# A change to a kernel

A Trainium2 kernel in raw Bass. Each change is traced through the code before it is run; then its result is given, and at the end why.

## The inputs

From the reference program:

~~~python
kernel_name = 'mk_vit_tower_d1_tok_img2048_r4_a6f3b7'
~~~

The reference program's inputs, by name, type and shape:

~~~text
x: float32 [16, 192, 64, 2]
L0_tok_log_dt: float32 [192]
L0_tok_B_ri: float32 [192, 64, 2]
L0_tok_inv_A_real: float32 [192, 64]
L0_tok_A_imag: float32 [192, 64]
L0_attn_weight_qkv: float32 [3072, 512]
L0_attn_weight_proj: float32 [512, 2048]
L0_ffn_router_weight: float32 [64, 512]
L0_ffn_router_bias: float32 [64]
L0_ffn_expert_bias: float32 [64, 512]
~~~

## The kernel

This version passes the check below. Parts that the changes do not touch are left out, as marked.

~~~python
from contextlib import ExitStack
import numpy as np
import concourse.bass as bass
from concourse import mybir
F32 = mybir.dt.float32
F16 = mybir.dt.float16
I32 = mybir.dt.int32
ALU = mybir.AluOpType
ACT = mybir.ActivationFunctionType
AX_X = mybir.AxisListType.X
RMAX = bass.bass_isa.ReduceOp.max
P = 128
BATCH, SEQ, MODES = 16, 192, 64
HID = 512
NKV, QPG, D = 4, 4, 128
NH = NKV * QPG
GROUP = QPG + 2
KT = HID // P
PAIRS = BATCH // 2
PT = 2 * SEQ
TT = PT // P
S0, S1 = P, SEQ - P
EXPERTS, TOP_K = 64, 8
EPS = 1e-5
NK_, NA, NJ = 16, HID // P, 8
NKA = NK_ + NA
NTAB = NKA + NJ
TAB_H = 32
CH = 8
CPG, NCH = TAB_H // CH, SEQ // CH
STORE_H = 16
BANK_H = 4
HHALF = SEQ // 2
X_SCALE = 2.0 ** 10
W_SCALE = 2.0 ** 14
QKV_STORE = 2.0 ** 9
P_SCALE = 2.0 ** 14
QKV_EVAC = QKV_STORE / (X_SCALE * W_SCALE)
OUT_EVAC = 1.0 / P_SCALE
NORM_FLOOR = 2.0 ** -60
MASKED = -1e30
ROUND = 1.5 * 2.0 ** 23
TWO_PI = 6.283185
# ... lines 44 to 47 left out
C_L = C_M1 + SEQ
C_OFF = C_L + NTAB
C_HALF = C_OFF + NTAB
C_ONE = C_HALF + 3
NCONST = C_ONE + 1
# ... lines 53 to 65 left out
RING = 5
def padded(g, prev, nxt):
    return prev and nxt and g < NKV - 1
# ... lines 69 to 89 left out
def body_tasks(prev, nxt):
    return [t for g in range(NKV) for t in slot_tasks(g, prev, nxt)]
TASKS = {
# ... lines 93 to 98 left out
SEGMENTS = list(TASKS)
ON_SCALAR = ("A", "V", "T", "D", "XX")
INDEX = {seg: {t: i for i, t in enumerate(ts)} for seg, ts in TASKS.items()}
SCALAR_INDEX = {seg: {t: i for i, t in enumerate([t for t in ts if t[0] in ON_SCALAR])} for seg, ts in TASKS.items()}
class Where:
    def __init__(self, seg, p):
        self.seg, self.p = seg, p
        self.prev = seg in ("mid", "last")
        self.next = seg in ("first", "mid")
class Signal:
    def __init__(self, sem, lead=0, first=0, mid=0, last=0, tail=0):
        self.sem = sem
        self.n = dict(lead=lead, first=first, mid=mid, last=last, tail=tail)
    def at(self, w, k):
        n, i = self.n, SEGMENTS.index(w.seg)
        before = sum(n[s] * (PAIRS - 2 if s == "mid" else 1) for s in SEGMENTS[:i])
        if w.seg != "mid":
            return before + k
        return w.p * n["mid"] + (before - n["mid"] + k)
def count(f):
    return {seg: f(seg) for seg in SEGMENTS}
def await_(eng, signal, w, k):
    v = signal.at(w, k)
    if not (isinstance(v, int) and v <= 0):
        eng.wait_ge(signal.sem, v)
def await_apart(eng, signal, w, k, spare):
    await_(eng, signal, w, k)
    if not isinstance(w.p, int):
        eng.sem_inc(spare, 1)
def vit_tower(nc, x, log_dt, b_ri, inv_a_real, a_imag, w_qkv, w_proj, r_weight, r_bias, e_bias, const, out):
    with ExitStack() as ctx:
        def sb(name, shape, dt=F32, c=ctx):
            return c.enter_context(nc.sbuf_tensor(name, shape, dt))
        def sem(name):
            return ctx.enter_context(nc.semaphore(name))
        h_dram = nc.dram_tensor("h_tokens", (BATCH * SEQ, HID), F32, kind="Internal").ap()
        out_rows = out.rearrange("c s l -> (c s) l")
        bank = [ctx.enter_context(nc.psum_tensor(f"bank{i}", [P, 512], F32)) for i in range(8)]
# ... lines 137 to 148 left out
        alpha, beta = wsc[:, 8:9], wsc[:, 10:11]
        one = ExitStack()
        G = sb("G", [P, 2, BATCH, SEQ], c=one)
        ht = sb("ht", [P, 2, STORE_H, P], c=one)
        x_a = ht[0:HHALF, :, :, :].rearrange("p i h b -> p (i h b)").rearrange("p (c s d m) -> p c s d m", c=BATCH // 2, s=2, d=2)
        phase_t = sb("phase_t", [P, TAB_H, NTAB], c=one)
        decay_t = sb("decay_t", [P, TAB_H, NTAB], c=one)
        sin_t = sb("sin_t", [P, 2, TAB_H, NTAB], c=one)
        cos_t = sb("cos_t", [P, 2, TAB_H, NTAB], c=one)
        pf_i = sb("pf_i", [P, 2, TAB_H, NA], c=one)
        pg = sb("pg", [P, 4, TAB_H, NA], c=one)
        ur = sb("ur", [P, SEQ], c=one)
        re = sb("re", [P, SEQ], c=one)
        fr = sb("fr", [P, SEQ], c=one)
        fi = sb("fi", [P, SEQ], c=one)
        junk = sb("junk", [P, 1024], F16, c=one)
        r_in = sb("r_in", [EXPERTS, HID], c=one)
        par = ExitStack()
        x_b = sb("x_b", [HHALF, BATCH // 2, 2, 2, 2 * MODES], c=par)
        par_in = sb("par_in", [HHALF, 2, 2, 2, MODES], c=par)
        b_in = sb("b_in", [HHALF, 2, 2, 2 * MODES], c=par)
        el = sb("el", [P, 2, SEQ], c=par)
        ev = sb("ev", [P, 4, 2, SEQ], c=par)
        pw = sb("pw", [P, 15, SEQ], c=par)
        bw = sb("bw", [P, 8, SEQ], c=par)
        par.close()
        QA = sb("QA", [P, 2, CH, NJ, NK_], c=one)
        QB = sb("QB", [P, 2, CH, NJ, NK_], c=one)
        CP = sb("CP", [P, 2, CH, NA, BATCH], c=one)
        CB = sb("CB", [P, 2, CH, NA, BATCH], c=one)
        one.close()
        results, weights = bank[0:3], bank[3:5]
        cos_j = bank[5][:, :].rearrange("p (i h j) -> p i h j", i=2, h=TAB_H)
        pf_r = bank[6][:, 0:2 * TAB_H * NA].rearrange("p (i h a) -> p i h a", i=2, h=TAB_H)
        CA = bank[7][:, :].rearrange("p (h a c) -> p h a c", h=CH, a=NA)
        H = sb("H", [P, TT, HID])
# ... lines 185 to 192 left out
        V = sb("V", [P, 2, TT, NKV * D], F16)
# ... lines 194 to 217 left out
        exps_made, norm_in, a_inverse, b_over_a, exp_less_one = (
            sem(s) for s in ("exps_made", "norm_in", "a_inverse", "b_over_a", "exp_less_one"))
        b_made = sem("b_made")
        decay_arg, decay, phase = sem("decay_arg"), sem("decay"), sem("phase")
        sines, cosines, sin_made, cos_made = (sem(s) for s in ("sines", "cosines", "sin_made", "cos_made"))
        cb_made, qb_made, cp_made = sem("cb_made"), sem("qb_made"), sem("cp_made")
# ... lines 224 to 253 left out
        LEAD, FIRST, LAST, TAIL = Where("lead", 0), Where("first", 0), Where("last", PAIRS - 1), Where("tail", PAIRS)
        def banks_of(w, g, b2, r2):
            return 1 + (b2 == 1 and r2 == 1 and padded(g, w.prev, w.next))
        def bodies(eng, lead, body, tail):
            lead(LEAD)
            body(FIRST)
            with eng.Fori(1, PAIRS - 1) as p:
                body(Where("mid", p))
            body(LAST)
            tail(TAIL)
        NG = NCH // CPG
        GT = 2 + BATCH
        W_TASKS = [("q", j) for j in range(NKV * GROUP)] + [("p", j, e) for j in range(KT) for e in range(0, NH, 4)]
        SQ_EACH, ROOTS = 3, 7
        NORM_MAX = ROOTS + 1
        W_FROM, W_EACH = ROOTS + 2, 3
        ARGS, SINES, SQUARED, POWERS = 0, 1, 2, 3
        BEHIND = 1
        def w_tasks(c):
            n = len(W_TASKS)
            return range(min(n, max(0, c - W_FROM) * W_EACH), min(n, max(0, c + 1 - W_FROM) * W_EACH))
        def head_pieces(part, j):
            if j < QPG:
                first = qT[:, part, :, j * S0:(j + 1) * S0]
                rest = qT[:, part, :, QPG * S0 + j * S1:QPG * S0 + (j + 1) * S1]
            else:
                first, rest = kT[:, part, :, 0:S0], kT[:, part, :, S0:SEQ]
            return [(first, lambda b: b[:, 0:2 * S0].rearrange("p (b s) -> p b s", b=2)),
                    (rest, lambda b: b[:, 2 * S0:PT].rearrange("p (b s) -> p b s", b=2))]
        def token_pieces(part, j):
            def piece(at, start, n):
                return (xT[:, part, :, at:at + n], lambda b: b[:, :].rearrange("p (k s) -> p k s", k=KT)[:, :, start:start + n])
            if j == 0:
                return [piece(0, 0, P)]
            if j == 1:
                return [piece(2 * S0, 0, S1), piece(S0, S1, P - S1)]
            return [piece(S0 + P - S1, 0, S1), piece(2 * S0 + S1, S1, S1)]
        def probs_out(part, i):
            if i < 2:
                return PT0[:, part, i, :, 0:S0]
            if i == 2:
                return PT0[:, part].rearrange("p b h s -> p (b h) s")[:, :, S0:SEQ]
            return PT1[:, part, :, :]
        def probs_in(b, i):
            if i < 2:
                return b[:, :].rearrange("p (h s) -> p h s", h=QPG)
            if i == 2:
                return b[:, :].rearrange("p (h s) -> p h s", h=2 * QPG)
            return b[:, 0:2 * P].rearrange("p (h s) -> p h s", h=QPG)
        def in_table(c):
            return c // CPG % 2, slice(CH * (c % CPG), CH * (c % CPG + 1))
        def j_of(t):
            return t.unsqueeze(3).broadcast_to([P, CH, NJ, NK_])
        def k_of(t):
            return t.unsqueeze(2).broadcast_to([P, CH, NJ, NK_])
        def g_of(r, c):
            return G[:, r, :, CH * c:CH * (c + 1)].rearrange("p c h -> p h c").unsqueeze(2).broadcast_to([P, CH, NA, BATCH])
        def a_of(t):
            return t.unsqueeze(3).broadcast_to([P, CH, NA, BATCH])
        def by_channel(v, g, n):
            return v[:, TAB_H * g:TAB_H * (g + 1)].unsqueeze(2).broadcast_to([P, TAB_H, n])
        def by_column(c0):
            return cst[:, c0:c0 + NTAB].unsqueeze(1).broadcast_to([P, TAB_H, NTAB])
        @block.sync
# ... lines 318 to 341 left out
            def load_h(w, q):
                sp.dma_start(H[:, :, :], h_dram[bass.ds(q * PT, PT), :].rearrange("(t p) l -> p t l", p=P)).then_inc(h_in.sem, 16)
            def lead(w):
                for i in range(2):
                    sp.wait_ge(ht_stored[i], 16 * NA * (SEQ // STORE_H // 2))
                load_h(w, 0)
            def body(w):
                if w.next:
                    await_(sp, xn_ready, w, 0)
                    load_h(w, w.p + 1)
                if w.prev:
                    await_(sp, acc_free, w, TT)
                sp.dma_start(Hr[:, :, :], h_dram[bass.ds(w.p * PT, PT), :].rearrange("(t p) l -> p t l", p=P)).then_inc(hr_in.sem, 16)
                if w.prev:
                    store_out(w, w.p - 1)
            def store_out(w, q):
                await_(sp, out_ready, w, 1)
                sp.dma_start(out_rows[bass.ds(q * PT, PT), :].rearrange("(t p) l -> p t l", p=P),
                             z[:, :, :]).then_inc(out_stored.sem, 16)
            def tail(w):
                store_out(w, PAIRS - 1)
                await_(sp, out_stored, w, 16)
            bodies(sp, lead, body, tail)
        @block.tensor
        def _(pe):
            pe.wait_ge(const_in, 16)
            na, nb = [0], [0]
            def bank_a():
                if na[0] >= len(results):
                    pe.wait_ge(a_free, na[0] - len(results) + 1)
                na[0] += 1
                return results[(na[0] - 1) % len(results)]
            def bank_b():
                if nb[0] >= len(weights):
                    pe.wait_ge(b_free, nb[0] - len(weights) + 1)
                nb[0] += 1
                return weights[(nb[0] - 1) % len(weights)]
# ... lines 379 to 431 left out
            def take(w, task):
                i = INDEX[w.seg][task]
                await_(pe, free, w, i + 1 - RING)
                return ring_bank[(ring_start(w) + i) % RING]
            def ready(w, task):
                await_(pe, free, w, INDEX[w.seg][task] + 1)
            def split_product(b, pairs_, rhs_of, lhs_of, last=True):
                n = len(pairs_)
                for i, t in enumerate(pairs_):
                    for c, (l, r) in enumerate(((0, 0), (0, 1), (1, 0))):
                        mm = pe.matmul(b, lhs_of(t, l), rhs_of(t, r), start=(i == 0 and c == 0),
                                       stop=(last and i == n - 1 and c == 2))
                return mm
            def xx(w):
                for j in range(TT):
                    await_(pe, xn_ready, w, j + 1)
                    b = take(w, ("XX", j))
                    for k in range(KT):
                        mm = pe.transpose(b[:, k * P:(k + 1) * P], xn[:, j, k * P:(k + 1) * P], ident)
                    mm.then_inc(full.sem, 1)
            def project(w, u, x_task):
                if x_task is not None:
                    ready(*x_task)
                for j in range(QPG + 1):
                    b = take(w, ("A", u, j))
                    row = GROUP * (u % NKV) + j
                    split_product(b[:, 0:PT], range(KT), lambda t, r: xT[:, r, t, :],
                                  lambda t, l: wq[:, row, l, t, :]).then_inc(full.sem, 1)
            def values(w):
                for t in range(TT):
                    b = take(w, ("V", t))
                    split_product(b[:, :], range(KT), lambda k, r: wq[:, QPG + 1::GROUP, r, k, :],
                                  lambda k, l: xT[:, l, k, t * P:(t + 1) * P]).then_inc(full.sem, 1)
# ... lines 465 to 495 left out
            def turn_z(w):
                for j in range(TT):
                    await_(pe, z_ready, w, j + 1)
                    b = take(w, ("Z", j))
                    for k in range(KT):
                        mm = pe.transpose(b[:, k * P:(k + 1) * P], z[:, j, k * P:(k + 1) * P], ident)
                    mm.then_inc(full.sem, 1)
            def logits(w):
                ready(w, ("Z", TT - 1))
                b = take(w, ("LG",))
                for j in range(TT):
                    for k in range(KT):
                        mm = pe.matmul(b[:, j * EXPERTS:(j + 1) * EXPERTS], zT[:, j, k, :], rwT[:, k, :],
                                       start=(k == 0), stop=(k == KT - 1))
                mm.then_inc(full.sem, 1)
            def turn_weights(w):
                b = take(w, ("WT",))
                await_apart(pe, w_ready, w, 1, pe_passed)
                for j in range(TT):
                    mm = pe.transpose(b[0:EXPERTS, j * P:(j + 1) * P], lg[:, 0, j, :], ident)
                mm.then_inc(full.sem, 1)
            def experts(w):
                ready(w, ("WT",))
                for j in range(TT):
                    b = take(w, ("EB", j))
                    pe.matmul(b[:, :], wT[:, j, :], eb[:, :], start=True, stop=True).then_inc(full.sem, 1)
            def lead(w):
                xx(w)
                project(w, 0, (w, ("XX", TT - 1)))
            def body(w):
                for g in range(NKV):
                    if g == 0:
                        if w.seg == "first":
                            await_(pe, free, LEAD, INDEX["lead"][("A", 0, QPG)] + 1)
                        elif w.seg == "mid":
                            await_(pe, free, w, INDEX["mid"][("A", NKV, QPG)] + 1 - len(TASKS["mid"]))
                        else:
                            await_(pe, free, w, INDEX["mid"][("A", NKV, QPG)] + 1 - len(TASKS["mid"]))
                    else:
                        ready(w, ("A", g, QPG))
# ... lines 536 to 540 left out
                    if g == 0 and w.prev:
                        await_(pe, free, w, INDEX["mid"][("D", NKV - 1, 1, 1)] + 1 - len(TASKS["mid"]))
                    if g > 0 or w.prev:
                        output_group(w, (g - 1) % NKV, (0, 1) if g > 0 else (0,))
# ... lines 545 to 572 left out
            def output_group(w, g, tiles):
                if g < NKV - 1:
                    ready(w, ("D", g, 1, 1))
                for j in tiles:
                    if g == 0 and w.prev:
                        await_(pe, acc_free, w, j + 1)
                    for h in range(QPG):
                        for c, (l, r) in enumerate(((0, 0), (0, 1), (1, 0))):
                            mm = pe.matmul(acc[j][:, :], oT[:, l, h, j * P:(j + 1) * P], wp[:, :, g * QPG + h, r, :],
                                           start=(g == 0 and h == 0 and c == 0), stop=(g == NKV - 1 and h == QPG - 1 and c == 2))
                    if g == NKV - 1:
                        mm.then_inc(acc_full.sem, 1)
            def tail(w):
                await_(pe, free, LAST, INDEX["last"][("D", NKV - 1, 1, 1)] + 1)
                output_group(w, NKV - 1, range(TT))
                turn_z(w)
                logits(w)
                turn_weights(w)
                experts(w)
            bodies(pe, lead, body, tail)
        @block.scalar
        def _(act):
            na = [0]
            def bank_a():
                na[0] += 1
                act.wait_ge(a_full, na[0])
                return results[(na[0] - 1) % len(results)]
            def cp(out_, in_):
                return act.activation(out_, in_, ACT.Copy)
            b = bank_a()
            cp(pw[:, 0, :], b[:, 0:SEQ])
            cp(el[:, 1, :], b[:, SEQ:2 * SEQ]).then_inc(a_free, 1)
            b = bank_a()
            cp(pw[:, 1:3, :], b[:, 0:2 * SEQ].rearrange("p (k h) -> p k h", k=2)).then_inc(a_free, 1)
            def moduli(g):
                act.wait_ge(decay_arg, g + 1)
                act.activation(decay_t[:, :, :], decay_t[:, :, :], ACT.Exp).then_inc(decay, 1)
            def sine_values(g):
                i = g % 2
                if g >= 2:
                    act.wait_ge(qb_made, CPG * (g - 1))
                    act.wait_ge(cp_made, CPG * (g - 1))
                act.wait_ge(phase, g + 1)
                act.activation(cos_t[:, i], phase_t[:, :, :], ACT.Sin, scale=TWO_PI / 2).then_inc(act1, 1)
                act.activation(sin_t[:, i, :, 0:NKA], phase_t[:, :, 0:NKA], ACT.Sin, scale=TWO_PI)
                act.activation(sin_t[:, i, :, NKA:], phase_t[:, :, NKA:], ACT.Sin, scale=-TWO_PI).then_inc(sines, 1)
            def cosine_values(g):
                i = g % 2
                act.wait_ge(act1, 2 * g + 1)
                act.activation(cos_t[:, i], cos_t[:, i], ACT.Square).then_inc(act1, 1)
                act.wait_ge(act1, 2 * g + 2)
                act.activation(cos_t[:, i], cos_t[:, i], ACT.Identity, scale=-2.0, bias=cst[:, C_ONE:C_ONE + 1]).then_inc(cosines, 1)
            for c in range(0, BATCH, 2):
                for r in range(2):
# ... lines 627 to 629 left out
            act.wait_ge(trig_in, 1)
            act.activation(pw[:, 6, :], re[:, :], ACT.Tanh, scale=0.5).then_inc(trig, 1)
            act.activation(pw[:, 7, :], pw[:, 5, :], ACT.Sin, scale=TWO_PI).then_inc(trig, 1)
            act.activation(pw[:, 8, :], pw[:, 5, :], ACT.Sin, scale=TWO_PI / 2).then_inc(trig, 1)
            moduli(0)
            sine_values(0)
# ... lines 636 to 638 left out
            n_sq = [0]
            def square(n):
                for i in range(n_sq[0], min(20, n_sq[0] + n)):
                    if i == 0:
                        act.wait_ge(wq_loaded, 16)
                    if i == 12:
                        act.wait_ge(wp_loaded, 16)
                    src = wq_flat[:, i * 1024:(i + 1) * 1024] if i < 12 else wp_flat[:, (i - 12) * 1024:(i - 11) * 1024]
                    if i:
                        act.wait_ge(squares, i)
                    act.activation(junk[:, :], src, ACT.Square, scale=2.0 ** -7, accum_out=sq[:, i:i + 1]).then_inc(squares, 1)
                n_sq[0] += n
            def table_part(c):
                g = c // CPG + 1
                if g < NG:
                    if c % CPG == ARGS:
                        moduli(g)
                    if c % CPG == SINES:
                        sine_values(g)
                    if c % CPG == SQUARED:
                        cosine_values(g)
            for c in range(BEHIND):
                table_part(c)
            for c in range(NCH):
                table_part(c + BEHIND)
                if c < ROOTS:
                    square(SQ_EACH)
                if c == ROOTS:
                    act.wait_ge(norms, 1)
                    act.activation(wsc[:, 2:4], wsc[:, 0:2], ACT.Sqrt, scale=2.0 ** 14).then_inc(roots, 1)
                store, h0 = divmod(CH * c, STORE_H)
                if h0 == 0 and store >= 2:
                    act.wait_ge(ht_stored[store % 2], 16 * NA * (store // 2))
                for h in range(h0, h0 + CH, BANK_H):
# ... lines 673 to 675 left out
                    for t in w_tasks(c)[:1] if h == h0 else w_tasks(c)[1:]:
# ... lines 677 to 682 left out
                        else:
                            hi = wp[:, W_TASKS[t][1], W_TASKS[t][2]:W_TASKS[t][2] + 4, 0, :]
                        act.activation(hi, src, ACT.Copy, scale=s_q if W_TASKS[t][0] == "q" else s_p).then_inc(b_hi, 1)
            act.preload_act_table(ACT.Exp)
            def copy_part(w, task, pieces, scale=1.0):
                i = INDEX[w.seg][task]
                await_(act, full, w, i + 1)
                b = ring_bank[(ring_start(w) + i) % RING]
                for out_, in_of in pieces:
                    ins = act.activation(out_, in_of(b), ACT.Copy, scale=scale)
                ins.then_inc(part_hi.sem, 1)
            def project(w, u):
                for j in range(QPG + 1):
                    copy_part(w, ("A", u, j), head_pieces(0, j), QKV_EVAC)
            def xx(w):
                for j in range(TT):
                    copy_part(w, ("XX", j), token_pieces(0, j), X_SCALE)
            def lead(w):
                xx(w)
                project(w, 0)
            def router_exp(w):
                await_(act, lg_in, w, 1)
                act.activation(lg[:, 1], lg[:, 0], ACT.Exp).then_inc(lg_exp.sem, 1)
            def body(w):
                for g in range(NKV):
# ... lines 708 to 731 left out
        def _(pool):
            npool = [0]
            def own(ins):
                npool[0] += 1
                ins.then_inc(pool1, 1)
                pool.wait_ge(pool1, npool[0])
            def decay_args(g):
                if g:
                    pool.wait_ge(sin_made, g)
                    pool.wait_ge(cos_made, g)
                pool.tensor_tensor(decay_t[:, :, :], by_channel(re, g, NTAB), by_column(C_L), ALU.mult).then_inc(decay_arg, 1)
            def table(g):
                i = g % 2
                pool.wait_ge(decay, g + 1)
                pool.wait_ge(sines, g + 1)
                own(pool.tensor_tensor(sin_t[:, i], sin_t[:, i], decay_t[:, :, :], ALU.mult))
                pool.tensor_tensor(pg[:, 2], sin_t[:, i, :, NK_:NKA], by_channel(fr, g, NA), ALU.mult).then_inc(sin_made, 1)
                pool.wait_ge(cos_made, g + 1)
                own(pool.tensor_tensor(pg[:, 3], cos_t[:, i, :, NK_:NKA], by_channel(fi, g, NA), ALU.mult))
                pool.wait_ge(sin_made, g + 1)
                own(pool.tensor_tensor(pf_i[:, i], pg[:, 2], pg[:, 3], ALU.add))
            pool.wait_ge(const_in, 16)
            pool.wait_ge(exps_made, 1)
            pool.wait_ge(a_free, 2)
            a_im, b_re, b_im = (pw[:, i, :] for i in range(3))
            a_re = ev[:, 2, 1, :]
            pool.tensor_tensor(bw[:, 4, :], a_re, a_re, ALU.mult)
            own(pool.tensor_tensor(bw[:, 5, :], a_im, a_im, ALU.mult))
            pool.tensor_tensor(bw[:, 0, :], bw[:, 4, :], bw[:, 5, :], ALU.add).then_inc(norm_in, 1)
            pool.tensor_tensor(bw[:, 2, :], b_im, a_im, ALU.mult)
            own(pool.tensor_tensor(bw[:, 3, :], b_re, a_re, ALU.mult))
            own(pool.tensor_tensor(bw[:, 6, :], bw[:, 2, :], bw[:, 3, :], ALU.subtract))
            pool.tensor_tensor(bw[:, 4, :], b_re, a_im, ALU.mult)
            own(pool.tensor_tensor(bw[:, 5, :], b_im, a_re, ALU.mult))
            own(pool.tensor_tensor(bw[:, 7, :], bw[:, 4, :], bw[:, 5, :], ALU.add))
            pool.wait_ge(trig_in, 1)
            decay_args(0)
            pool.wait_ge(a_inverse, 1)
            pool.tensor_tensor(bw[:, 2, :], bw[:, 6, :], bw[:, 1, :], ALU.mult)
            own(pool.tensor_tensor(bw[:, 3, :], bw[:, 7, :], bw[:, 1, :], ALU.mult))
            pool.sem_inc(b_over_a, 1)
            pool.wait_ge(exp_less_one, 1)
            pool.tensor_tensor(bw[:, 4, :], pw[:, 14, :], bw[:, 2, :], ALU.mult)
            own(pool.tensor_tensor(bw[:, 5, :], pw[:, 13, :], bw[:, 3, :], ALU.mult))
            pool.tensor_tensor(fi[:, :], bw[:, 4, :], bw[:, 5, :], ALU.subtract).then_inc(b_made, 1)
            pool.wait_ge(b_made, 2)
            table(0)
            for c in range(NCH):
                g = c // CPG
                if c % CPG == ARGS and g + 1 < NG:
                    decay_args(g + 1)
                if c % CPG == POWERS and g + 1 < NG:
                    table(g + 1)
                if c == NORM_MAX:
                    pool.wait_ge(roots, 1)
                    pool.partition_all_reduce(wsc[:, 4:6], wsc[:, 2:4], P, RMAX).then_inc(norm_max, 1)
                i, hs = in_table(c)
                if c == 0:
                    pool.wait_ge(a_free, GT)
                if c >= 2:
                    pool.wait_ge(cp_made, c - 1)
                    pool.wait_ge(a_full, GT + CH // BANK_H * (c - 1))
                pool.tensor_tensor(CB[:, c % 2], g_of(1, c), a_of(pf_i[:, i, hs]), ALU.mult).then_inc(cb_made, 1)
                pool.tensor_tensor(QB[:, c % 2], j_of(sin_t[:, i, hs, NKA:]), k_of(sin_t[:, i, hs, 0:NK_]), ALU.mult).then_inc(qb_made, 1)
            def normalise(w, g):
                for b2 in range(2):
                    await_(pool, recips, w, 2 * g + b2 + 1)
                    pool.tensor_tensor(P0[:, b2], P0[:, b2], rec[:, b2, 0:QPG].unsqueeze(2).broadcast_to([P, QPG, S0]), ALU.mult)
                    r1 = rec[:, b2, QPG:6].unsqueeze(2)
                    pool.tensor_tensor(P1[:, :, b2, 0:S0], P1[:, :, b2, 0:S0], r1.broadcast_to([P, 2, S0]), ALU.mult)
                    pool.tensor_tensor(P2[:, :, b2], P1[:, :, b2, S0:SEQ], r1.broadcast_to([P, 2, S1]), ALU.mult).then_inc(probs.sem, 1)
            def root(w, which, var, done):
                await_(pool, var, w, 1)
                pool.tensor_tensor(rstd[:, which, 1], rstd[:, which, 0], cst[:, C_HALF:C_HALF + TT], ALU.pow).then_inc(done.sem, 1)
            def body(w):
                for g in range(NKV):
                    normalise(w, g)
                    if g == 1 and w.prev:
                        root(w, 1, f_var, f_rstd)
                    if g == 1 and w.next:
                        root(w, 0, x_var, x_rstd)
            bodies(pool, lambda w: root(w, 0, x_var, x_rstd), body, lambda w: root(w, 1, f_var, f_rstd))
        @block.vector
        def _(dve):
            nd = [0]
            def own(ins):
                nd[0] += 1
                ins.then_inc(dve1, 1)
                dve.wait_ge(dve1, nd[0])
            def tt(o, a, b, op):
                own(dve.tensor_tensor(o, a, b, op))
            def ts(o, a, s1, s2, op0, op1):
                own(dve.tensor_scalar(o, a, s1, s2, op0, op1))
            def stt(o, a, s, b, op0, op1):
                own(dve.scalar_tensor_tensor(out=o, in0=a, scalar=s, in1=b, op0=op0, op1=op1))
            def low_weights(t):
                dve.wait_ge(b_hi, t + 1)
                task = W_TASKS[t]
                src = weights[t % len(weights)][:, :].rearrange("p (k d) -> p k d", k=4)
                if task[0] == "q":
                    hi, lo = wq[:, task[1], 0, :, :], wq[:, task[1], 1, :, :]
                else:
                    hi, lo = (wp[:, task[1], task[2]:task[2] + 4, i, :] for i in range(2))
                dve.scalar_tensor_tensor(out=lo, in0=src, scalar=s_q if task[0] == "q" else s_p, in1=hi,
                                         op0=ALU.mult, op1=ALU.subtract).then_inc(b_free, 1)
            dve.wait_ge(par_loaded, 16 * 7)
            dve.wait_ge(a_free, 2)
# ... lines 839 to 848 left out
            own(dve.tensor_scalar(e3.bitcast(I32), e0.bitcast(I32), 23, None, ALU.logical_shift_left, ALU.bypass))
            dve.scalar_tensor_tensor(out=e2, in0=e2, scalar=1.0, in1=e3, op0=ALU.add, op1=ALU.mult).then_inc(exps_made, 1)
            dve.wait_ge(exps_made, 1)
            dt, a = ev[:, 2, 0, :], ev[:, 2, 1, :]
# ... lines 853 to 859 left out
            ts(r(5), r(3), 0.5, None, ALU.mult, ALU.bypass)
            ts(r(4), r(5), ROUND, -ROUND, ALU.add, ALU.add)
            own(dve.tensor_tensor(r(5), r(5), r(4), ALU.subtract))
            dve.tensor_copy(r(4), r(5)).then_inc(trig_in, 1)
            def phases(g):
                if g:
                    dve.wait_ge(cosines, g)
                if g >= 2:
                    dve.wait_ge(cp_made, CPG * (g - 1))
                    dve.wait_ge(qb_made, CPG * (g - 1))
                tt(phase_t[:, :, :], by_channel(ur, g, NTAB), by_column(C_L), ALU.mult)
                tt(phase_t[:, :, :], phase_t[:, :, :], by_column(C_OFF), ALU.add)
                ts(cos_t[:, g % 2], phase_t[:, :, :], ROUND, -ROUND, ALU.add, ALU.add)
                dve.tensor_tensor(phase_t[:, :, :], phase_t[:, :, :], cos_t[:, g % 2], ALU.subtract).then_inc(phase, 1)
            def table(g):
                i = g % 2
                dve.wait_ge(decay, g + 1)
                dve.wait_ge(cosines, g + 1)
                own(dve.tensor_tensor(cos_t[:, i, :, 0:NKA], cos_t[:, i, :, 0:NKA], decay_t[:, :, 0:NKA], ALU.mult))
                dve.tensor_tensor(cos_j[:, i], cos_t[:, i, :, NKA:], decay_t[:, :, NKA:], ALU.mult).then_inc(cos_made, 1)
                tt(pg[:, 0], cos_t[:, i, :, NK_:NKA], by_channel(fr, g, NA), ALU.mult)
                dve.wait_ge(sin_made, g + 1)
                tt(pg[:, 1], sin_t[:, i, :, NK_:NKA], by_channel(fi, g, NA), ALU.mult)
                tt(pf_r[:, i], pg[:, 0], pg[:, 1], ALU.subtract)
            phases(0)
            dve.wait_ge(norm_in, 1)
            ts(bw[:, 0, :], bw[:, 0, :], 0.5, None, ALU.mult, ALU.bypass)
            dve.reciprocal(bw[:, 1, :], bw[:, 0, :]).then_inc(a_inverse, 1)
            dve.wait_ge(trig, 3)
            t_, sy, qy = r(6), r(7), r(8)
            ts(r(9), t_, -1.0, 1.0, ALU.mult, ALU.add)
            own(dve.reciprocal(r(10), r(9)))
            stt(r(9), t_, 2.0, r(10), ALU.mult, ALU.mult)
            tt(r(10), qy, qy, ALU.mult)
# ... lines 894 to 896 left out
            ts(r(13), r(12), -1.0, 1.0, ALU.mult, ALU.add)
            stt(r(14), r(9), 1.0, r(11), ALU.add, ALU.mult)
            tt(r(13), r(13), r(9), ALU.mult)
            dve.tensor_tensor(r(13), r(13), r(12), ALU.subtract).then_inc(exp_less_one, 1)
            dve.wait_ge(exp_less_one, 1)
            dve.wait_ge(b_over_a, 1)
            tt(r(10), r(13), bw[:, 2, :], ALU.mult)
            tt(r(11), r(14), bw[:, 3, :], ALU.mult)
            dve.tensor_tensor(fr[:, :], r(10), r(11), ALU.add).then_inc(b_made, 1)
            dve.wait_ge(b_made, 2)
            table(0)
            for c in range(NCH):
                g = c // CPG
                i, hs = in_table(c)
                for t in w_tasks(c - 2)[2:] if c >= 2 else ():
                    low_weights(t)
                if c % CPG == ARGS and g + 1 < NG:
                    phases(g + 1)
                if c % CPG == POWERS and g + 1 < NG:
                    table(g + 1)
                if c == ROOTS:
                    dve.wait_ge(squares, 20)
                    own(dve.tensor_reduce(wsc[:, 0:1], sq[:, 0:12], AX_X, ALU.add))
                    own(dve.tensor_reduce(wsc[:, 1:2], sq[:, 12:20], AX_X, ALU.add))
                    dve.tensor_scalar(wsc[:, 0:2], wsc[:, 0:2], NORM_FLOOR, None, ALU.max, ALU.bypass).then_inc(norms, 1)
                if c == W_FROM:
                    dve.wait_ge(norm_max, 1)
# ... lines 924 to 935 left out
                if c:
                    dve.wait_ge(cp_made, c)
                own(dve.tensor_tensor(CA, g_of(0, c), a_of(pf_r[:, i, hs]), ALU.mult))
                dve.tensor_tensor(QA[:, c % 2], j_of(cos_j[:, i, hs]), k_of(cos_t[:, i, hs, 0:NK_]), ALU.mult)
                for t in w_tasks(c - 1)[:1] if c else ():
                    low_weights(t)
                dve.wait_ge(cb_made, c + 1)
                dve.tensor_tensor(CP[:, c % 2], CA, CB[:, c % 2], ALU.subtract).then_inc(cp_made, 1)
                for t in w_tasks(c - 1)[1:2] if c else ():
                    low_weights(t)
# ... lines 946 to 948 left out
            dve.wait_ge(b_full, t + 1)
            dve.tensor_copy(rwT[:, :, :], weights[t % len(weights)][:, 0:KT * EXPERTS].rearrange("p (k e) -> p k e", k=KT)).then_inc(b_free, 1)
            steps = [0]
            def step(w, ins, apart=False):
                steps[0] += 1
                ins.then_inc(vec.sem, 1)
                if apart:
                    await_apart(dve, vec, w, steps[0], dve_passed)
                else:
                    await_(dve, vec, w, steps[0])
            def of(w, task):
                i = INDEX[w.seg][task]
                return ring_bank[(ring_start(w) + i) % RING]
            def low_part(w, task, pieces, hi_pieces, scale, banks=1):
                await_(dve, part_hi, w, SCALAR_INDEX[w.seg][task] + 1)
                for (lo, in_of), (hi, _) in zip(pieces, hi_pieces):
                    ins = dve.scalar_tensor_tensor(out=lo, in0=in_of(of(w, task)), scalar=scale, in1=hi,
                                                   op0=ALU.mult, op1=ALU.subtract)
                ins.then_inc(free.sem, banks)
            def h_stats(w):
                await_apart(dve, h_in, w, 16, dve_passed)
                for j in range(TT):
                    ins = dve.bn_stats(stat[:, 0, j, 0:6], H[:, j, :])
                step(w, ins, apart=True)
                normal(w, 0, x_var, vec, steps[0])
            def normal(w, which, var, signal, k):
                await_apart(dve, signal, w, k, dve_passed)
                for j in range(TT):
                    ins = dve.bn_aggr(mv[:, which, j, :], stat[:, which, j, 0:6])
                step(w, ins)
                dve.tensor_scalar(rstd[:, which, 0], mv[:, which, :, 1], EPS, None, ALU.add, ALU.bypass).then_inc(var.sem, 1)
            def x_norm(w):
                await_(dve, x_rstd, w, 1)
                for j in range(TT):
                    dve.tensor_scalar(xn[:, j, :], H[:, j, :], mv[:, 0, j, 0:1], rstd[:, 0, 1, j:j + 1],
                                      ALU.subtract, ALU.mult).then_inc(xn_ready.sem, 1)
            def xx(w):
                for j in range(TT):
                    low_part(w, ("XX", j), token_pieces(1, j), token_pieces(0, j), X_SCALE)
            def project(w, u, j):
                low_part(w, ("A", u, j), head_pieces(1, j), head_pieces(0, j), QKV_EVAC)
            def mask_max(w, g, b2):
# ... lines 991 to 1000 left out
                await_(dve, free, w, INDEX[w.seg][("S", g, b2, 1)] + 1)
                dve.tensor_scalar(nmx[:, b2, :], mx[:, b2, :], wsc[:, 9:10], None, ALU.mult, ALU.bypass).then_inc(neg_max.sem, 1)
            def reciprocals(w, g, b2):
                await_(dve, exps, w, 2 * g + b2 + 1)
                dve.reciprocal(rec[:, b2, :], sums[:, b2, :]).then_inc(recips.sem, 1)
            def residual(w):
                await_(dve, hr_in, w, 0)
                await_(dve, out_ready, w, 0)
                for j in range(TT):
                    await_(dve, acc_full, w, j + 1)
                    dve.scalar_tensor_tensor(out=h2[:, j, :], in0=acc[j][:, :], scalar=beta, in1=Hr[:, j, :],
                                             op0=ALU.mult, op1=ALU.add).then_inc(acc_free.sem, 1)
                for j in range(TT):
                    await_(dve, acc_free, w, j + 1)
                    ins = dve.bn_stats(stat[:, 1, j, 0:6], h2[:, j, :])
                step(w, ins, apart=True)
                normal(w, 1, f_var, vec, steps[0])
            def z_norm(w):
                await_(dve, f_rstd, w, 1)
                await_(dve, out_stored, w, 0)
                for j in range(TT):
                    dve.tensor_scalar(z[:, j, :], h2[:, j, :], mv[:, 1, j, 0:1], rstd[:, 1, 1, j:j + 1],
                                      ALU.subtract, ALU.mult).then_inc(z_ready.sem, 1)
            def z_turned(w):
                for j in range(TT):
                    await_(dve, full, w, INDEX[w.seg][("Z", j)] + 1)
                    dve.tensor_copy(zT[:, j], of(w, ("Z", j))[:, :].rearrange("p (k s) -> p k s", k=KT)).then_inc(free.sem, 1)
            def router_in(w):
                await_(dve, full, w, INDEX[w.seg][("LG",)] + 1)
                dve.tensor_tensor(lg[:, 0], of(w, ("LG",))[:, 0:TT * EXPERTS].rearrange("p (t e) -> p t e", t=TT),
                                  rb[:, :].unsqueeze(1).broadcast_to([P, TT, EXPERTS]), ALU.add).then_inc(free.sem, 1)
                await_(dve, free, w, INDEX[w.seg][("LG",)] + 1)
                step(w, dve.tensor_reduce(small[:, 0, :], lg[:, 0], AX_X, ALU.max))
                dve.tensor_tensor(lg[:, 0], lg[:, 0], small[:, 0, :].unsqueeze(2).broadcast_to([P, TT, EXPERTS]),
                                  ALU.subtract).then_inc(lg_in.sem, 1)
            def router_out(w):
                await_(dve, lg_exp, w, 1)
# ... lines 1038 to 1054 left out
            def weights_turned(w):
                await_(dve, full, w, INDEX[w.seg][("WT",)] + 1)
                dve.tensor_copy(wT[:, :, :], of(w, ("WT",))[0:EXPERTS, 0:TT * P].rearrange("p (t s) -> p t s", t=TT)).then_inc(free.sem, 1)
            def finish(w):
                for j in range(TT):
                    await_(dve, full, w, INDEX[w.seg][("EB", j)] + 1)
                    dve.tensor_tensor(z[:, j, :], of(w, ("EB", j))[:, :], h2[:, j, :], ALU.add).then_inc(free.sem, 1)
                await_(dve, free, w, INDEX[w.seg][("EB", TT - 1)] + 1)
                dve.tensor_copy(small[:, 0, :], small[:, 1, :]).then_inc(out_ready.sem, 1)
            def lead(w):
                steps[0] = 0
                h_stats(w)
                x_norm(w)
                xx(w)
                for j in range(QPG + 1):
                    project(w, 0, j)
                assert steps[0] == vec.n["lead"]
# ... lines 1072 to 1116 left out
            def tail(w):
                steps[0] = 0
                residual(w)
                z_norm(w)
                z_turned(w)
                router_in(w)
                router_out(w)
                weights_turned(w)
                finish(w)
            bodies(dve, lead, body, tail)
def ring_start(w):
    at, n = 0, {}
    for seg in SEGMENTS:
        n[seg] = at
        at = (at + len(TASKS[seg])) % RING
    assert len(TASKS["mid"]) % RING == 0
    return n[w.seg]
_INS = ["x", "L0_tok_log_dt", "L0_tok_B_ri", "L0_tok_inv_A_real", "L0_tok_A_imag", "L0_attn_weight_qkv",
        "L0_attn_weight_proj", "L0_ffn_router_weight", "L0_ffn_router_bias", "L0_ffn_expert_bias"]
def kernel(**inputs):
# ... lines 1137 to 1140 left out
    for name in _INS:
        a = np.ascontiguousarray(inputs[name])
        arrays[f"in_{name}"] = a
        args.append(nc.dram_tensor(f"in_{name}", a.shape, mybir.dt.from_np(a.dtype), kind="ExternalInput").ap())
    arrays["shape_constants"] = shape_constants()
    args.append(nc.dram_tensor("shape_constants", (P, NCONST), F32, kind="ExternalInput").ap())
    out = nc.dram_tensor("out", (BATCH, SEQ, HID), F32, kind="ExternalOutput").ap()
# ... lines 1148 to 1151 left out
~~~

## The check

Each version is built for the chip and then run in the instruction-level simulator with its race detector on. The run must end, and the outputs must be finite and agree with the reference within bounds. A version can fail by a data race, a semaphore race, a deadlock, NaN or inf, wrong values, a read of memory that it has not written, or a refusal by the build. The simulator fills memory that was never written with NaN and refuses most reads of bytes that still belong to an earlier tile. The race detector takes semaphore waits and drains, with what follows from them, as order. Queue order serves between TensorE's matmuls and transposes, except in the row-tile case below; on another engine it does not order a compute instruction's write after an earlier compute instruction's read, whatever the distance. It also counts as data races, when nothing orders them, two engines on one PSUM bank and 32-partition quadrant, reads included; two matmuls from different row tiles of one tiling mode into one bank and quadrant; and two Pool instructions in which different Q7 cores both read or both write the same 16 partitions, the cores being counted from each operand's start partition. A wait on an engine's compute instruction covers its earlier compute instructions. Most reads of SBUF or PSUM bytes last written under another tensor's name are refused, padding included.

## Change 1, to the kernel above

~~~diff
--- before.py
+++ after.py
@@ -152,7 +152,8 @@
         ht = sb("ht", [P, 2, STORE_H, P], c=one)
         x_a = ht[0:HHALF, :, :, :].rearrange("p i h b -> p (i h b)").rearrange("p (c s d m) -> p c s d m", c=BATCH // 2, s=2, d=2)
         phase_t = sb("phase_t", [P, TAB_H, NTAB], c=one)
-        decay_t = sb("decay_t", [P, TAB_H, NTAB], c=one)
+        whole = sb("whole", [P, TAB_H, NTAB], c=one)
+        decay_t = sb("decay_t", [P, 2, TAB_H, NTAB], c=one)
         sin_t = sb("sin_t", [P, 2, TAB_H, NTAB], c=one)
         cos_t = sb("cos_t", [P, 2, TAB_H, NTAB], c=one)
         pf_i = sb("pf_i", [P, 2, TAB_H, NA], c=one)
@@ -170,7 +171,8 @@
         el = sb("el", [P, 2, SEQ], c=par)
         ev = sb("ev", [P, 4, 2, SEQ], c=par)
         pw = sb("pw", [P, 15, SEQ], c=par)
-        bw = sb("bw", [P, 8, SEQ], c=par)
+        ab_rows = sb("ab_rows", [P, 2, SEQ], c=par)
+        bw = [ev[:, i, k, :] for i in (0, 1, 3) for k in range(2)] + [ab_rows[:, k, :] for k in range(2)]
         par.close()
         QA = sb("QA", [P, 2, CH, NJ, NK_], c=one)
         QB = sb("QB", [P, 2, CH, NJ, NK_], c=one)
@@ -264,14 +266,16 @@
         NG = NCH // CPG
         GT = 2 + BATCH
         W_TASKS = [("q", j) for j in range(NKV * GROUP)] + [("p", j, e) for j in range(KT) for e in range(0, NH, 4)]
-        SQ_EACH, ROOTS = 3, 7
+        SQ_FIRST, SQ_EACH, ROOTS = 5, 2, 8
         NORM_MAX = ROOTS + 1
-        W_FROM, W_EACH = ROOTS + 2, 3
-        ARGS, SINES, SQUARED, POWERS = 0, 1, 2, 3
-        BEHIND = 1
+        W_FROM, W_TO = ROOTS + 2, NCH
+        ARGS, PHASES, MODULI, SINES, SQUARED, POWERS = -2, -2, -2, -1, 0, 3
+        def table_at(c, part):
+            g, rest = divmod(c - part, CPG)
+            return g + 1 if rest == 0 and 0 < g + 1 < NG else None
         def w_tasks(c):
-            n = len(W_TASKS)
-            return range(min(n, max(0, c - W_FROM) * W_EACH), min(n, max(0, c + 1 - W_FROM) * W_EACH))
+            start, end = (len(W_TASKS) * min(max(i - W_FROM, 0), W_TO - W_FROM) // (W_TO - W_FROM) for i in (c, c + 1))
+            return range(start, end)
         def head_pieces(part, j):
             if j < QPG:
                 first = qT[:, part, :, j * S0:(j + 1) * S0]
@@ -606,7 +610,7 @@
             cp(pw[:, 1:3, :], b[:, 0:2 * SEQ].rearrange("p (k h) -> p k h", k=2)).then_inc(a_free, 1)
             def moduli(g):
                 act.wait_ge(decay_arg, g + 1)
-                act.activation(decay_t[:, :, :], decay_t[:, :, :], ACT.Exp).then_inc(decay, 1)
+                act.activation(decay_t[:, g % 2], decay_t[:, g % 2], ACT.Exp).then_inc(decay, 1)
             def sine_values(g):
                 i = g % 2
                 if g >= 2:
@@ -648,19 +652,15 @@
                         act.wait_ge(squares, i)
                     act.activation(junk[:, :], src, ACT.Square, scale=2.0 ** -7, accum_out=sq[:, i:i + 1]).then_inc(squares, 1)
                 n_sq[0] += n
-            def table_part(c):
-                g = c // CPG + 1
-                if g < NG:
-                    if c % CPG == ARGS:
-                        moduli(g)
-                    if c % CPG == SINES:
-                        sine_values(g)
-                    if c % CPG == SQUARED:
-                        cosine_values(g)
-            for c in range(BEHIND):
-                table_part(c)
+            def table_parts(c):
+                for part, make in ((MODULI, moduli), (SINES, sine_values), (SQUARED, cosine_values)):
+                    if table_at(c, part):
+                        make(table_at(c, part))
+            square(SQ_FIRST)
+            for c in range(-CPG, 0):
+                table_parts(c)
             for c in range(NCH):
-                table_part(c + BEHIND)
+                table_parts(c)
                 if c < ROOTS:
                     square(SQ_EACH)
                 if c == ROOTS:
@@ -736,15 +736,15 @@
                 ins.then_inc(pool1, 1)
                 pool.wait_ge(pool1, npool[0])
             def decay_args(g):
-                if g:
-                    pool.wait_ge(sin_made, g)
-                    pool.wait_ge(cos_made, g)
-                pool.tensor_tensor(decay_t[:, :, :], by_channel(re, g, NTAB), by_column(C_L), ALU.mult).then_inc(decay_arg, 1)
+                if g >= 2:
+                    pool.wait_ge(sin_made, g - 1)
+                    pool.wait_ge(cos_made, g - 1)
+                pool.tensor_tensor(decay_t[:, g % 2], by_channel(re, g, NTAB), by_column(C_L), ALU.mult).then_inc(decay_arg, 1)
             def table(g):
                 i = g % 2
                 pool.wait_ge(decay, g + 1)
                 pool.wait_ge(sines, g + 1)
-                own(pool.tensor_tensor(sin_t[:, i], sin_t[:, i], decay_t[:, :, :], ALU.mult))
+                own(pool.tensor_tensor(sin_t[:, i], sin_t[:, i], decay_t[:, i], ALU.mult))
                 pool.tensor_tensor(pg[:, 2], sin_t[:, i, :, NK_:NKA], by_channel(fr, g, NA), ALU.mult).then_inc(sin_made, 1)
                 pool.wait_ge(cos_made, g + 1)
                 own(pool.tensor_tensor(pg[:, 3], cos_t[:, i, :, NK_:NKA], by_channel(fi, g, NA), ALU.mult))
@@ -755,33 +755,36 @@
             pool.wait_ge(a_free, 2)
             a_im, b_re, b_im = (pw[:, i, :] for i in range(3))
             a_re = ev[:, 2, 1, :]
-            pool.tensor_tensor(bw[:, 4, :], a_re, a_re, ALU.mult)
-            own(pool.tensor_tensor(bw[:, 5, :], a_im, a_im, ALU.mult))
-            pool.tensor_tensor(bw[:, 0, :], bw[:, 4, :], bw[:, 5, :], ALU.add).then_inc(norm_in, 1)
-            pool.tensor_tensor(bw[:, 2, :], b_im, a_im, ALU.mult)
-            own(pool.tensor_tensor(bw[:, 3, :], b_re, a_re, ALU.mult))
-            own(pool.tensor_tensor(bw[:, 6, :], bw[:, 2, :], bw[:, 3, :], ALU.subtract))
-            pool.tensor_tensor(bw[:, 4, :], b_re, a_im, ALU.mult)
-            own(pool.tensor_tensor(bw[:, 5, :], b_im, a_re, ALU.mult))
-            own(pool.tensor_tensor(bw[:, 7, :], bw[:, 4, :], bw[:, 5, :], ALU.add))
+            pool.tensor_tensor(bw[4], a_re, a_re, ALU.mult)
+            own(pool.tensor_tensor(bw[5], a_im, a_im, ALU.mult))
+            pool.tensor_tensor(bw[0], bw[4], bw[5], ALU.add).then_inc(norm_in, 1)
+            pool.tensor_tensor(bw[2], b_im, a_im, ALU.mult)
+            own(pool.tensor_tensor(bw[3], b_re, a_re, ALU.mult))
+            own(pool.tensor_tensor(bw[6], bw[2], bw[3], ALU.subtract))
+            pool.tensor_tensor(bw[4], b_re, a_im, ALU.mult)
+            own(pool.tensor_tensor(bw[5], b_im, a_re, ALU.mult))
+            own(pool.tensor_tensor(bw[7], bw[4], bw[5], ALU.add))
             pool.wait_ge(trig_in, 1)
             decay_args(0)
             pool.wait_ge(a_inverse, 1)
-            pool.tensor_tensor(bw[:, 2, :], bw[:, 6, :], bw[:, 1, :], ALU.mult)
-            own(pool.tensor_tensor(bw[:, 3, :], bw[:, 7, :], bw[:, 1, :], ALU.mult))
+            pool.tensor_tensor(bw[2], bw[6], bw[1], ALU.mult)
+            own(pool.tensor_tensor(bw[3], bw[7], bw[1], ALU.mult))
             pool.sem_inc(b_over_a, 1)
             pool.wait_ge(exp_less_one, 1)
-            pool.tensor_tensor(bw[:, 4, :], pw[:, 14, :], bw[:, 2, :], ALU.mult)
-            own(pool.tensor_tensor(bw[:, 5, :], pw[:, 13, :], bw[:, 3, :], ALU.mult))
-            pool.tensor_tensor(fi[:, :], bw[:, 4, :], bw[:, 5, :], ALU.subtract).then_inc(b_made, 1)
+            pool.tensor_tensor(bw[4], pw[:, 14, :], bw[2], ALU.mult)
+            own(pool.tensor_tensor(bw[5], pw[:, 13, :], bw[3], ALU.mult))
+            pool.tensor_tensor(fi[:, :], bw[4], bw[5], ALU.subtract).then_inc(b_made, 1)
             pool.wait_ge(b_made, 2)
             table(0)
+            def table_parts(c):
+                for part, make in ((ARGS, decay_args), (POWERS, table)):
+                    if table_at(c, part):
+                        make(table_at(c, part))
+            for c in range(-CPG, 0):
+                table_parts(c)
             for c in range(NCH):
                 g = c // CPG
-                if c % CPG == ARGS and g + 1 < NG:
-                    decay_args(g + 1)
-                if c % CPG == POWERS and g + 1 < NG:
-                    table(g + 1)
+                table_parts(c)
                 if c == NORM_MAX:
                     pool.wait_ge(roots, 1)
                     pool.partition_all_reduce(wsc[:, 4:6], wsc[:, 2:4], P, RMAX).then_inc(norm_max, 1)
@@ -863,28 +866,25 @@
             dve.tensor_copy(r(4), r(5)).then_inc(trig_in, 1)
             def phases(g):
                 if g:
-                    dve.wait_ge(cosines, g)
-                if g >= 2:
-                    dve.wait_ge(cp_made, CPG * (g - 1))
-                    dve.wait_ge(qb_made, CPG * (g - 1))
+                    dve.wait_ge(sines, g)
                 tt(phase_t[:, :, :], by_channel(ur, g, NTAB), by_column(C_L), ALU.mult)
                 tt(phase_t[:, :, :], phase_t[:, :, :], by_column(C_OFF), ALU.add)
-                ts(cos_t[:, g % 2], phase_t[:, :, :], ROUND, -ROUND, ALU.add, ALU.add)
-                dve.tensor_tensor(phase_t[:, :, :], phase_t[:, :, :], cos_t[:, g % 2], ALU.subtract).then_inc(phase, 1)
+                ts(whole[:, :, :], phase_t[:, :, :], ROUND, -ROUND, ALU.add, ALU.add)
+                dve.tensor_tensor(phase_t[:, :, :], phase_t[:, :, :], whole[:, :, :], ALU.subtract).then_inc(phase, 1)
             def table(g):
                 i = g % 2
                 dve.wait_ge(decay, g + 1)
                 dve.wait_ge(cosines, g + 1)
-                own(dve.tensor_tensor(cos_t[:, i, :, 0:NKA], cos_t[:, i, :, 0:NKA], decay_t[:, :, 0:NKA], ALU.mult))
-                dve.tensor_tensor(cos_j[:, i], cos_t[:, i, :, NKA:], decay_t[:, :, NKA:], ALU.mult).then_inc(cos_made, 1)
+                own(dve.tensor_tensor(cos_t[:, i, :, 0:NKA], cos_t[:, i, :, 0:NKA], decay_t[:, i, :, 0:NKA], ALU.mult))
+                dve.tensor_tensor(cos_j[:, i], cos_t[:, i, :, NKA:], decay_t[:, i, :, NKA:], ALU.mult).then_inc(cos_made, 1)
                 tt(pg[:, 0], cos_t[:, i, :, NK_:NKA], by_channel(fr, g, NA), ALU.mult)
                 dve.wait_ge(sin_made, g + 1)
                 tt(pg[:, 1], sin_t[:, i, :, NK_:NKA], by_channel(fi, g, NA), ALU.mult)
                 tt(pf_r[:, i], pg[:, 0], pg[:, 1], ALU.subtract)
             phases(0)
             dve.wait_ge(norm_in, 1)
-            ts(bw[:, 0, :], bw[:, 0, :], 0.5, None, ALU.mult, ALU.bypass)
-            dve.reciprocal(bw[:, 1, :], bw[:, 0, :]).then_inc(a_inverse, 1)
+            ts(bw[0], bw[0], 0.5, None, ALU.mult, ALU.bypass)
+            dve.reciprocal(bw[1], bw[0]).then_inc(a_inverse, 1)
             dve.wait_ge(trig, 3)
             t_, sy, qy = r(6), r(7), r(8)
             ts(r(9), t_, -1.0, 1.0, ALU.mult, ALU.add)
@@ -900,20 +900,23 @@
             dve.tensor_tensor(r(13), r(13), r(12), ALU.subtract).then_inc(exp_less_one, 1)
             dve.wait_ge(exp_less_one, 1)
             dve.wait_ge(b_over_a, 1)
-            tt(r(10), r(13), bw[:, 2, :], ALU.mult)
-            tt(r(11), r(14), bw[:, 3, :], ALU.mult)
+            tt(r(10), r(13), bw[2], ALU.mult)
+            tt(r(11), r(14), bw[3], ALU.mult)
             dve.tensor_tensor(fr[:, :], r(10), r(11), ALU.add).then_inc(b_made, 1)
             dve.wait_ge(b_made, 2)
             table(0)
+            def table_parts(c):
+                for part, make in ((PHASES, phases), (POWERS, table)):
+                    if table_at(c, part):
+                        make(table_at(c, part))
+            for c in range(-CPG, 0):
+                table_parts(c)
             for c in range(NCH):
                 g = c // CPG
                 i, hs = in_table(c)
                 for t in w_tasks(c - 2)[2:] if c >= 2 else ():
                     low_weights(t)
-                if c % CPG == ARGS and g + 1 < NG:
-                    phases(g + 1)
-                if c % CPG == POWERS and g + 1 < NG:
-                    table(g + 1)
+                table_parts(c)
                 if c == ROOTS:
                     dve.wait_ge(squares, 20)
                     own(dve.tensor_reduce(wsc[:, 0:1], sq[:, 0:12], AX_X, ALU.add))
~~~

### Trace

1. The diff in order.
- Allocation: adds `whole` (3584 B per partition) and gives `decay_t` two slots. `bw` becomes a list: six rows in `ev` (rows 0, 1, 3) and two in the new `ab_rows`.
- Constants: `SQ_FIRST, SQ_EACH, ROOTS = 5, 2, 8`, `W_FROM` 10, `W_TO` 24, negative part offsets, `table_at`, and proportional `w_tasks`.
- ACT: `moduli` uses slot `g % 2`; `table_parts` runs from c = -4; five squares come before the loop.
- Pool: `decay_args` waits on g-1 from g = 2; slot indices; `bw[k]`; `table_parts`.
- DVE: `phases` waits only `sines`, with `whole` as scratch; `table` slots; `bw[k]`; `table_parts`.

2. Space. Before `par`, `one` holds G 24576, ht 16384, phase 3584, decay 3584, sin 7168, cos 7168, pf_i 1024, pg 2048, four rows 3072, junk 2048 and r_in 2048, which is 72704. The old `par` is 16384+2048+2048+1536+6144+11520+6144 = 45824. The new one ends in 1536 instead of 6144, so it is 41216. The peak goes from 118528 to 79872+41216 = 121088, a growth of 2560. wq and wp take 49152+32768 = 81920, giving 203008. The usable size is about 208 KiB, leaving about 9,800 for constants, eb, rwT, rb, wsc and sq. Those visible in kind come to roughly 6 KB. Their declarations are left out, so the total cannot be closed exactly, but nothing shown exceeds the limit.

3. Do the new `bw` rows hit live `ev` values? Pool's first write is `bw[4]` = ev[:,3,0], after `pool.wait_ge(exps_made, 1)`. DVE's last printed use of e3 is the instruction that increments `exps_made`. The values needed later, `dt` and `a`, are ev row 2, which the list skips. Lines 853-859 are left out; the printed lines show only `dt, a` drawn from `ev`. Each `bw` row is written before it is read: bw[1] by DVE under `a_inverse`, bw[6] and bw[7] by Pool under `own`.

4. Overlay after `par.close()`. From the par base, QA is 0-8192, QB to 16384, CP to 20480 and CB to 24576. `ev` starts at 22016, so CB now covers bw[0], bw[1], bw[2] and part of bw[3] (24320 on). Previously `bw` began at 39680, out of reach. Can Pool's CB(0) overwrite bw[2] while DVE reads it? DVE reads bw[2] and bw[3] in `tt`, each waited, before `fr` increments `b_made`. Pool passes `pool.wait_ge(b_made, 2)` before `table(0)` and CB(0). `b_made` gets one increment from each engine, so 2 includes DVE's. Pool's own reads precede an `own` wait. DVE reads CB only after `cb_made`, written under the CB name. Row 2 of `ev` (25088-26624) lies beyond CB. Closed by the `b_made` wait.

5. Schedule with CPG 4, NG 6.
- `table_at(c, -2)`: c = -2, 2, 6, 10, 14 give 1..5; c = 18 gives 6, refused.
- SINES -1: c = -1, 3, 7, 11, 15. SQUARED 0: c = 0, 4, 8, 12, 16. POWERS 3: c = 3, 7, ..., 19; c = -1 gives 0, refused, since `table(0)` is made separately.
- Each g occurs once on each engine. `act1` still alternates: sine(1) makes 3, cosine(1) waits 3, then makes 4.

6. Two decay slots. `decay_args(2)` overwrites slot 0 after sin_made>=1 and cos_made>=1. Pool's read of slot 0 is waited by `own` before the `sin_made` instruction, and DVE's second read carries `cos_made`. `decay_args(5)` waits for 4, which is table(3), slot 1. `decay_args(1)` writes the untouched slot 1. ACT's exp follows `decay_arg`, and readers wait `decay` >= g+1. An extra early count for slot g+1 does no harm, since counts are in order from one engine.

7. The removed waits in `phases`: cosines, cp_made and qb_made. They protected cos_t as scratch, which is no longer written there. phase_t is read by three ACT instructions of sine_values(g-1); the last carries `sines`, and `dve.wait_ge(sines, g)` covers them. `whole` was last read by phases(g-1)'s final subtract; two `own` waits precede the next write, and they cover earlier DVE work. The cos_t and sin_t slots are rewritten by ACT only after cp_made and qb_made >= 4(g-1), which cover QA and QB reads of group g-2.

8. Does moving sine_values earlier lock up? ACT at c = 3 waits cp_made>=4, before evacuating chunk 3. DVE's CP(3) needs table(1): cosines 2 came at ACT c = 0. Pool's CB(3) needs a_full>=18+2*2 = 22, that is chunks 0 and 1, whose banks ACT freed by c = 2. No need for ACT's iteration 3. At c = 15: a_full 46 means chunk 13. DVE's `low_weights` before CP(15) are tasks 10 and 11, from ACT iterations 13 and 14. PE's task 13 needs b_free 12, given by DVE's low_weights(11) once ACT has made b_hi 12 in the first half of iteration 14. No cycle. The start: ACT at -2 needs decay_arg 2 from Pool at -2, after table(0); ACT at -1 needs phase 2 from DVE at -2, which waits sines 1.

9. Norm chain. Squares: 5+2*8 = 21, capped at 20, finished by ACT c = 7. DVE waits for 20 at c = 8, ACT waits `norms` at c = 8, Pool waits `roots` at 9, DVE waits `norm_max` at 10, and weights begin at 10. The order is sound. `square(5)` early waits only for wq's load.

10. Weight split: 40 tasks over 14 chunks, starts 0, 2, 5, 8, ..., 34, 37, 40; c = 10 has 0-1, c = 23 has 37-39. The DVE loop ends with 33, 34 and 35 at c = 23, so 36-39 must follow the loop. Formerly task 39 was at c = 22 and nothing was left over. Lines 946-948, between the loop and `b_full, t + 1`, are left out; they set `t` and may handle the remainder. The verdict cannot rest on them.

11. Weighing. No fault follows from printed lines. The riskiest new access is CB over the bw rows in `ev`, closed by `pool.wait_ge(b_made, 2)`. Remaining doubts are the unprinted remainder after the loop (it would hang) and the unprinted space total. The forecast is a pass.

Verdict before the run: it passes the check (chance of passing: 84 in 100).

### Result

The version passed the check.

## Why change 1 passed

A near version deadlocked:

~~~text
DeadlockException: Deadlock detected!
simulate(): machine quiescent with 12 timeline(s) still parked — deadlock:
  The program has branches, so an instruction said to be still to come may never run.
  Core 0: DVE is stuck at I-5407 (TensorReduce, kernel.py:921): squares (Sem117) is 16 and must be >= 20. Everything found on this core that adds to it has run; ACT I-3935 (Activation, kernel.py:653) is the last in program order.
  Core 0: PL is stuck at I-4967 (PartitionAllReduce, kernel.py:789): roots (Sem119) is 0 and must be >= 1. ACT I-3947 (Activation, kernel.py:667) would add 1, but ACT is stuck at it.
[cut]
~~~

From that version to this one:

~~~diff
--- before.py
+++ after.py
@@ -267,8 +267,8 @@
         GT = 2 + BATCH
         W_TASKS = [("q", j) for j in range(NKV * GROUP)] + [("p", j, e) for j in range(KT) for e in range(0, NH, 4)]
-        SQ_FIRST, SQ_EACH, ROOTS = 4, 2, 8
+        SQ_FIRST, SQ_EACH, ROOTS = 5, 2, 8
         NORM_MAX = ROOTS + 1
         W_FROM, W_TO = ROOTS + 2, NCH
-        ARGS, PHASES, MODULI, SINES, SQUARED, POWERS = -1, 0, -1, 0, 1, 3
+        ARGS, PHASES, MODULI, SINES, SQUARED, POWERS = -2, -2, -2, -1, 0, 3
         def table_at(c, part):
             g, rest = divmod(c - part, CPG)
@@ -657,4 +657,5 @@
                     if table_at(c, part):
                         make(table_at(c, part))
+            square(SQ_FIRST)
             for c in range(-CPG, 0):
                 table_parts(c)
~~~

The place where it could most easily have stopped is the norm chain. DVE reaches `dve.wait_ge(squares, 20)` at c = ROOTS = 8. Before that, ACT's loop calls `square(SQ_EACH)` for c = 0 to 7, which makes 8 × 2 = 16 increments. `square(SQ_FIRST)` ahead of the loop adds 5, and `min(20, ...)` caps the sum of 21 at 20. ACT then meets `act.wait_ge(norms, 1)` at c = 8 with all 20 squares issued, so DVE can increment `norms`.

The near version lacks that call. Its message shows exactly 16 on `squares` where 20 are needed, with every increment already run. DVE never makes `norms`, so ACT likely sits at that wait ahead of the `roots` activation. The message names ACT as stuck at that activation, and Pool waits on `roots` at 0. The added call decides the case. The change of SQ_FIRST from 4 to 5 does not: 4 + 16 is already 20, and without the call the constant goes unused in the printed code (that mix is not run). The moved offsets play no part in this count.

The deciding rule, from the code and the message: a wait must not exceed the increments that can be issued before the engine that makes them itself waits for something that the waiting engine does only after that wait.

On a chip. No chip run of this version is shown, and a pass in the simulator leaves that open.

The trace in hindsight. The forecast was right. Step 9 decided it with "5+2*8 = 21, capped at 20", the count the near version misses by 4. One statement there is false: "`square(5)` early waits only for wq's load". For i = 1 to 4 it also executes `act.wait_ge(squares, i)`, ACT's own earlier squares, which is harmless. Step 7 is also wrong that all three removed waits protected `cos_t`: `dve.wait_ge(cosines, g)` counts group g-1, which uses the other `cos_t` slot, and it guarded `phase_t` against the Sin reads of that group. `dve.wait_ge(sines, g)` takes over that duty, so the conclusion stands. The other counts hold when recounted, among them the 2560-byte growth, CB ending at 24576 inside bw[3], and starts 34, 37, 40.

The simulator pass settles, for this build and run, the space total of step 2, the left-out `ev` uses of step 3, and the remainder 36-39 of step 10, each of which rested on left-out lines.

To carry over. When a fixed total of increments is redistributed between a prologue call and a loop, add up what is actually called before the consumer's wait, not what the constants suggest, and check that the producer does not itself wait on that consumer first.
